# A change to a kernel

A Trainium2 kernel in raw Bass for eight cores. Each change is traced through the code before it is run; then its result is given, and at the end why.

## The inputs

From the reference program:

~~~python
kernel_name = 'mk_sandwich_d1_jaxref_1024_3c224f'
def setup_inputs(seed: int = 0):
    np.random.seed(seed)
    _w = jnp.asarray
    def _L0_attn_setup():
        import jax, jax.numpy as jnp
        import numpy as np
        D_MODEL = 1024
        NUM_HEADS = 16
        D_K = D_MODEL // NUM_HEADS
        key = jax.random.key(seed)
        ks = jax.random.split(key, 9)
        s = 1.0 / np.sqrt(D_MODEL)
        x = jax.random.normal(ks[0], (2, 2048, D_MODEL), dtype=jnp.float32)
        Wq = jax.random.uniform(ks[1], (D_MODEL, D_MODEL), jnp.float32, -s, s)
        bq = jax.random.uniform(ks[2], (D_MODEL,), jnp.float32, -s, s)
        Wk = jax.random.uniform(ks[3], (D_MODEL, D_MODEL), jnp.float32, -s, s)
        bk = jax.random.uniform(ks[4], (D_MODEL,), jnp.float32, -s, s)
        Wv = jax.random.uniform(ks[5], (D_MODEL, D_MODEL), jnp.float32, -s, s)
        bv = jax.random.uniform(ks[6], (D_MODEL,), jnp.float32, -s, s)
        Wo = jax.random.uniform(ks[7], (D_MODEL, D_MODEL), jnp.float32, -s, s)
        bo = jax.random.uniform(ks[8], (D_MODEL,), jnp.float32, -s, s)
        return {'x': x, 'Wq': Wq, 'bq': bq, 'Wk': Wk, 'bk': bk, 'Wv': Wv, 'bv': bv, 'Wo': Wo, 'bo': bo}
    _L0_attn_in = _L0_attn_setup()
    def _L0_ffn_setup():
        import jax, jax.numpy as jnp
        import numpy as np
        DIM = 1024
        HIDDEN = 3072
        SCALE = 1.0 / 127.0
        def _dequant(w_int, dtype):
            return w_int.astype(dtype) * jnp.asarray(SCALE, dtype)
        key = jax.random.key(seed)
        k_x, k_g, k_u, k_d = jax.random.split(key, 4)
        x = jax.random.normal(k_x, (4, 2048, DIM), dtype=jnp.float32)
        w_gate = jax.random.randint(k_g, (HIDDEN, DIM), -127, 128, dtype=jnp.int32)
        w_up = jax.random.randint(k_u, (HIDDEN, DIM), -127, 128, dtype=jnp.int32)
        w_down = jax.random.randint(k_d, (DIM, HIDDEN), -127, 128, dtype=jnp.int32)
        return {'x': x, 'w_gate': w_gate, 'w_up': w_up, 'w_down': w_down}
    _L0_ffn_in = _L0_ffn_setup()
    _d = {
        "L0_attn_x": _L0_attn_in["x"],
        "L0_attn_Wq": _L0_attn_in["Wq"],
        "L0_attn_bq": _L0_attn_in["bq"],
        "L0_attn_Wk": _L0_attn_in["Wk"],
        "L0_attn_bk": _L0_attn_in["bk"],
        "L0_attn_Wv": _L0_attn_in["Wv"],
        "L0_attn_bv": _L0_attn_in["bv"],
        "L0_attn_Wo": _L0_attn_in["Wo"],
        "L0_attn_bo": _L0_attn_in["bo"],
        "L0_ffn_w_gate": _L0_ffn_in["w_gate"],
        "L0_ffn_w_up": _L0_ffn_in["w_up"],
        "L0_ffn_w_down": _L0_ffn_in["w_down"],
    }
    _x0 = _d["L0_attn_x"]
    _d["L0_attn_x"] = jax.random.normal(jax.random.fold_in(jax.random.key(seed), 1), (32, 2048, 1024), dtype=_x0.dtype)
    del _x0
    return _d
~~~

## The kernel

This version passes the check below. Parts that the changes do not touch are left out, as marked.

~~~python
import contextlib
import numpy as np
import concourse.bass as bass
import concourse.mybir as mybir
from concourse.bass_utils import run_bass_kernel_spmd
F32 = mybir.dt.float32
BF16 = mybir.dt.bfloat16
I32 = mybir.dt.int32
AF = mybir.ActivationFunctionType
ALU = mybir.AluOpType
D = 1024
S = 2048
NSEQ = 4
FF = 3072
EPS = 1e-5
QSC = 1.0 / 127.0
NPAIR = 8
NHC = FF // 128
RING = 5
NST = 6
VW = 132
OW = 66
KVW = 2048 + 512 + 16 * VW
NGAP = 128
class Plan:
    def __init__(self, nseq):
        self.nblk = 4 * nseq
        self.items = []
        self.bank = {}
        self.bank_was = {}
        self.bank_now = {}
        self.lnb = {}
        self.lnb_was = {}
        self.lnb_now = {}
        self.of = {}
        self.of_was = {}
        self.of_now = {}
        self.st = {}
        self.st_was = {}
        self.st_now = {}
        self.ring_key = []
        self.ring_no = {}
        self.ring_was = {}
        self.stores_at = {}
        self.res_at = {}
        self.nk = 0
        self.nv = 0
        self.kno = {}
        self.vno = {}
    def add(self, *item):
        self.items.append(item)
        return item
    def take_bank(self, item, b):
        self.bank[item] = b
        self.bank_was[item] = self.bank_now.get(b)
        self.bank_now[b] = item
    def take_st(self, item):
        k = len(self.st) % NST
        self.st[item] = k
        self.st_was[item] = self.st_now.get(k)
        self.st_now[k] = item
def resident(kind, blk):
    return kind in "kvq" and blk <= 4
def make_plan(nseq):
    p = Plan(nseq)
    nblk = p.nblk
    npairs = nblk * NPAIR
    fill = {"banks": [6, 7, 4, 5, 0, 1, 2, 3], "i": 0}
    open_bank = [None]
    def next_bank():
        b = fill["banks"][fill["i"] % len(fill["banks"])]
        fill["i"] += 1
        return next_bank() if b == open_bank[0] else b
    tasks = []
    def pump(n):
        for _ in range(n):
            if not tasks:
                return
            task = tasks.pop(0)
            if next(task["gen"], None) is None:
                task["done"] = True
            else:
                tasks.insert(min(1, len(tasks)), task)
    def start_task(gen):
        task = {"gen": gen, "done": False}
        tasks.append(task)
        return task
    def advance(task):
        made = next(task["gen"], None)
        if made is None:
            task["done"] = True
            tasks.remove(task)
        return made != 0
    def ensure(task):
        while not task["done"]:
            assert advance(task), "a task waits for a tile that is still held"
    units_left = {}
    ring = {"loaded": 0, "released": 0, "free": [None] * RING}
    def load_units():
        while (ring["loaded"] < len(p.ring_key)
               and ring["loaded"] - ring["released"] < RING):
            n = ring["loaded"]
            p.ring_was[n] = ring["free"][n % RING]
            p.add("ring", n)
            ring["loaded"] += 1
    last_res = [None]
    def unit_done(key, item):
        if resident(key[0], key[1]):
            last_res[0] = item
            return
        units_left[key] -= 1
        if units_left[key] == 0:
            ring["free"][p.ring_no[key] % RING] = item
            ring["released"] += 1
            load_units()
    lnb_held = [False] * 3
    lnb_sets = {1: [0, 1, 2], 3: [1, 2]}
    def lnb_free(which):
        free = [sl for sl in lnb_sets[which] if not lnb_held[sl]]
        return free[0] if free else None
    def lnb_take(item, sl):
        lnb_held[sl] = True
        p.lnb[item] = sl
        p.lnb_was[item] = p.lnb_now.get(sl)
    def lnb_give(sl, item):
        lnb_held[sl] = False
        p.lnb_now[sl] = item
    def xin_load(n):
        if n < 4 * nblk:
            p.add("xin", n)
    ln1_tasks = {}
    def ln1_task(blk, t4):
        n = 4 * blk + t4
        if t4 >= 2:
            ensure(ln1_tasks[blk][t4 - 2])
        p.take_st(p.add("ln1a", n))
        yield 1
        while lnb_free(1) is None or (t4 > 0 and not ln1_tasks[blk][t4 - 1]["done"]):
            yield 0
        lnb_take(("ln1b", n), lnb_free(1))
        p.add("ln1b", n)
        xin_load(n + 2)
    def ln1_start(blk):
        for t4 in range(4):
            ln1_tasks[blk][t4] = start_task(ln1_task(blk, t4))
    def tr1(blk, t4):
        def go():
            ensure(ln1_tasks[blk][t4])
            item = ("tr1", 4 * blk + t4)
            p.take_bank(item, next_bank())
            p.add(*item)
            lnb_give(p.lnb[("ln1b", 4 * blk + t4)], item)
        return go, ()
    def kq(kind, blk, oc):
        key = (kind, blk, oc // 2)
        def go():
            item = (kind, blk, oc)
            p.take_bank(item, next_bank())
            unit_done(key, item)
            p.kno[item] = p.nk
            p.nk += 1
            p.add(*item)
        return go, (key,)
    def v(blk, n, t4):
        keys = (("v", blk, 2 * n), ("v", blk, 2 * n + 1))
        def go():
            item = ("v", blk, n, t4)
            p.take_bank(item, next_bank())
            for key in keys:
                unit_done(key, item)
            p.vno[item] = p.nv
            p.nv += 1
            p.add(*item)
        return go, keys
    of_task = [None] * 3
    of_busy = [False] * 3
    of_n = [0]
    def of_take(who):
        sl = of_n[0] % 3
        of_n[0] += 1
        while of_busy[sl]:
            assert advance(of_task[sl]), "a norm cannot go on"
        of_busy[sl] = True
        p.of[who] = sl
        p.of_was[who] = p.of_now.get(sl)
    def of_give(who):
        of_busy[p.of[who]] = False
        p.of_now[p.of[who]] = who
    lno_tasks = {}
    def xr_load(n):
        if n < 4 * nblk:
            p.add("xr", n)
# ... lines 193 to 209 left out
    def o(blk, t4, n):
        keys = (("o", blk, 2 * n), ("o", blk, 2 * n + 1))
        def go():
            item = ("o", blk, t4, n)
            p.take_bank(item, next_bank())
            for key in keys:
                unit_done(key, item)
            who = ("o", 4 * blk + t4)
            if n == 0:
                of_take(who)
            p.add(*item)
            if n == 1:
                lno_tasks[4 * blk + t4] = start_task(lno_task(blk, t4))
                of_task[p.of[who]] = lno_tasks[4 * blk + t4]
        return go, keys
    def tr3(blk, t4):
        def go():
            n = 4 * blk + t4
            ensure(lno_tasks[n])
            p.take_bank(("tr3", n), next_bank())
            p.add("tr3", n)
            lnb_give(p.lnb[("lno4", n)], ("tr3", n))
        return go, ()
    def gu(blk, hc, which):
        key = ("g", blk, hc)
        def go():
            item = ("gu"[which], blk, hc)
            p.take_bank(item, next_bank())
            unit_done(key, item)
            p.add(*item)
        return go, (key,)
    fin_tasks = {}
    def fin_task(blk, t4):
        n = 4 * blk + t4
        p.take_st(p.add("fin1", n))
        yield 1
        p.add("fin2", n)
        of_give(("f", n))
        yield 1
        p.add("fin3", n)
    def d(blk, t4):
        state = {}
        n4 = 4 * blk + t4
        def piece(n, third):
            def go():
                if third == 0:
                    state["b"] = next_bank()
                    p.take_bank(("d", n4, n), state["b"])
                    if n == 0:
                        if t4 >= 2:
                            ensure(fin_tasks[n4 - 2])
                        of_take(("f", n4))
                        p.add("xf", n4)
                open_bank[0] = state["b"] if third < 2 else None
                p.add("d", n4, n, third)
                if third == 2 and n == 1:
                    fin_tasks[n4] = start_task(fin_task(blk, t4))
                    of_task[p.of[("f", n4)]] = fin_tasks[n4]
            return go, ()
        return [piece(n, third) for n in range(2) for third in range(3)]
    def kv_load(P):
        if P < npairs:
            p.stores_at[P] = (p.nk, p.nv)
            p.add("kv", P)
    def tr_a(P):
        p.take_bank(("trA", P), next_bank())
        p.add("trA", P)
    def qk_step(i):
        p.add("qk", i)
    def pv_step(i):
        P = i // 8
        p.add("pv", i)
        if i % 8 == 7:
            kv_load(P + 2)
            p.add("epi", P)
    def t1_list(blk):
        ln1_tasks[blk] = [None] * 4
        return [tr1(blk, t4) for t4 in range(4)]
    def spread(into, extra, lo, hi):
        out = list(into)
        for k in reversed(range(len(extra))):
            out.insert(lo + (k + 1) * (hi - lo) // len(extra), extra[k])
        return out
    def k_list(blk):
        return [kq("k", blk, oc) for oc in range(8)]
    def q_list(blk):
        return [kq("q", blk, oc) for oc in range(8)]
    def v_list(blk):
        return [v(blk, n, t4) for n in range(2) for t4 in range(4)]
    def kv_list(blk):
        return [c for pair in zip(k_list(blk), v_list(blk)) for c in pair]
    pro = t1_list(0) + kv_list(0)
    for blk in range(1, 4):
        pro = spread(pro, t1_list(blk), len(pro) - 8, len(pro))
        if blk == 1:
            pro += q_list(0)
        pro += kv_list(blk)
    pro_end = q_list(1)
    phases = []
    for b in range(nblk):
        late = b >= nblk - 4
        place = {}
        def lay(chunks, g0, g1):
            for k, c in enumerate(chunks):
                place.setdefault(g0 + k * (g1 - g0) // len(chunks), []).append(c)
        gus = [gu(b - 1, hc, which) for hc in range(NHC) for which in range(2)] if b else []
        if b == 0:
            if nblk > 4:
                lay(t1_list(4), 2, 10)
                lay(k_list(4) + v_list(4) + q_list(4), 10, 80)
            lay(q_list(2) + q_list(3), 80, NGAP - 4)
        else:
            front = []
            dl = [d(b - 2, t) for t in range(4)] if b >= 2 else None
            t3 = [tr3(b - 1, t) for t in range(4)]
            if dl:
                front += dl[0]
            for t in range(4):
                front += [o(b - 1, t, n) for n in range(2)]
                if dl and t in (1, 2):
                    front += dl[1][3 * (t - 1):3 * t]
            rest = []
            if dl:
                rest += dl[2] + dl[3]
            if b + 4 < nblk:
                rest += k_list(b + 4) + v_list(b + 4) + q_list(b + 4)
            rest = spread(rest, t3, 4, len(rest)) if rest else t3
            nf = len(front)
            g1 = NGAP - len(gus)
            f0 = 0 if b >= 2 else 3
            lay(front, f0, nf + f0)
            if not late:
                lay(rest, nf, g1)
                lay(gus, g1, NGAP)
            else:
                lay(rest + gus, nf, NGAP)
        if 5 <= b + 5 < nblk:
            lay(t1_list(b + 5), 88, NGAP)
        phases.append(place)
    last = nblk - 1
    post = []
    for t in range(4):
        post += [o(last, t, n) for n in range(2)] + d(last - 1, t)
    post += [tr3(last, t) for t in range(4)]
    post += [gu(last, hc, which) for hc in range(NHC) for which in range(2)]
    for t in range(4):
        post += d(last, t)
    for chunks in [place[g] for place in phases for g in sorted(place)] + [post]:
        for _, keys in chunks:
            for key in keys:
                if resident(key[0], key[1]):
                    continue
                if key not in units_left:
                    units_left[key] = 0
                    p.ring_no[key] = len(p.ring_key)
                    p.ring_key.append(key)
                units_left[key] += 1
    xin_load(0)
# ... lines 368 to 376 left out
    for t4 in range(2):
        pro.pop(0)[0]()
        ensure(ln1_tasks[0][t4 + 2])
    for u in range(4):
        p.add("res", "q", u)
    for n, c in enumerate(pro):
        if n in (2, 30, 50):
            ln1_start(1 + (2, 30, 50).index(n))
        c[0]()
        pump(1)
    kv_load(0)
    kv_load(1)
    lnb_sets[1] = [0]
    if nblk > 4:
        ln1_start(4)
    for c in pro_end:
        c[0]()
        pump(1)
    for k in "kvq":
        for u in range(4):
            p.add("park", k, u)
    late_casts = ([("cast", "o", u) for u in range(4)] + [("cast", "g", u) for u in range(NHC)]
                  + [("castd", u) for u in range(12)])
    fill["banks"] = [6, 7]
    p.attn_was = [p.bank_now.get(b) for b in range(6)]
    late_tr = []
    qk_step(0)
    for b in range(nblk):
        for ss in range(64):
            i = 64 * b + ss
            if i + 1 < 64 * nblk:
                qk_step(i + 1)
            for part in range(2):
                if part == 1:
                    pv_step(i)
                gap = 2 * ss + part
                if gap == 76 and 5 <= b + 5 < nblk:
                    ln1_start(b + 5)
                if b == 0 and gap == 100:
                    load_units()
                    xr_load(0)
                    xr_load(1)
                if late_casts and (gap % 6 == 0 if b else gap < 4 or gap % 6 == 0):
                    item = late_casts.pop(0)
                    p.res_at[item] = last_res[0]
                    p.add(*item)
                if gap % 16 == 2 and i >= 8:
                    late_tr.append(i // 8 - 1)
                if late_tr and open_bank[0] is None:
                    tr_a(late_tr.pop(0))
                for c in phases[b].get(gap, []):
                    c[0]()
                pump(2)
    fill["banks"] = [6, 7, 0, 1, 2, 3]
    for b in range(4):
        p.bank_now[b] = ("scores", b // 2)
    tr_a(npairs - 1)
    for c in post:
        c[0]()
        pump(2)
    while tasks:
        pump(1)
    return p
COUNTS = {
    "tr1": {"fill": 1, "aev": 1}, "k": {"fill": 1, "aev": 1}, "q": {"fill": 1, "aev": 1},
    "v": {"fill": 1, "dev": 1}, "o": {"fill": 1, "dev": 1}, "tr3": {"fill": 1, "dev": 1},
    "g": {"fill": 1, "tanh": 1, "dev": 1}, "u": {"fill": 1, "dev": 1},
    "ln1a": {"bn": 2, "pool": 2}, "ln1b": {"ap": 1},
    "lno1": {"bn": 2, "pool": 3}, "lno2": {"x1": 1}, "lno3": {"bn": 2, "pool": 2},
    "lno4": {"ap": 1}, "fin1": {"bn": 2, "pool": 5}, "fin2": {"fin": 1}, "fin3": {"fin": 1},
    "epi": {"rec": 1, "epi": 1}, "trA": {"fill": 1, "dev": 1},
}
def tally(items):
    now = {}
    at = {}
    for item in items:
        counts = COUNTS.get(item[0], {})
        if item[0] == "d" and item[3] == 2:
            counts = {"fill": 1, "aev": 1}
        for name, n in counts.items():
            now[name] = now.get(name, 0) + n
            at[(name, item)] = now[name]
    return at
class Waits:
    def __init__(self, e):
        self.e = e
        self.seen = {}
    def wait_ge(self, sem, value):
        if self.seen.get(sem.name, 0) < value:
            self.e.wait_ge(sem, value)
            self.seen[sem.name] = value
def build_program(nseq=NSEQ):
    nblk = 4 * nseq
    plan = make_plan(nseq)
    items = plan.items
    at = tally(items)
    nc = bass.Bass("TRN2", target_bir_lowering=False)
    dram = lambda n, shp, d, kind="Internal": nc.dram_tensor(n, shp, d, kind=kind).ap()
    X = dram("x", [nseq * S, D], F32, "ExternalInput")
    OUT = dram("out", [nseq * S, D], F32, "ExternalOutput")
    WSRC = {k: dram("w" + k, [4, 128, 2048], F32, "ExternalInput") for k in "kqvo"}
    WGU = dram("wgu", [NHC, 128, 2048], I32, "ExternalInput")
    WDN = dram("wdn", [128, NHC * D], I32, "ExternalInput")
    BKT = dram("bkt", [128, 8], F32, "ExternalInput")
    BQT = dram("bqt", [128, 8], F32, "ExternalInput")
    BV = dram("bv", [1, D], F32, "ExternalInput")
    BO = dram("bo", [1, D], F32, "ExternalInput")
    WBF = {k: dram("w" + k + "_bf", [4, 128, 2048], BF16) for k in "kqvo"}
    WBF["g"] = dram("wgu_bf", [NHC, 128, 2048], BF16)
    KD = dram("k_d", [nseq * NPAIR, 128, S], BF16)
    VD = dram("v_d", [nseq * NPAIR, 128, 16 * VW], BF16)
    QD = dram("q_d", [nblk * NPAIR, 128, 512], BF16)
    X1D = dram("x1_d", [nseq * S, D], F32)
    es = contextlib.ExitStack()
    sb = lambda n, shp, d: es.enter_context(nc.sbuf_tensor(n, shp, d)).ap()
    sem = lambda n: es.enter_context(nc.semaphore(n))
    wd_t = sb("wd_t", [128, NHC * D], BF16)
    ring = sb("ring", [128, RING * 2048], BF16)
# ... lines 495 to 522 left out
    ps = es.enter_context(nc.psum_tensor("ps", [128, 4096], F32)).ap()
# ... lines 524 to 531 left out
    s_res = {(k, u): sem("res_%s%d" % (k, u)) for k in "kvq" for u in range(4)}
    s_cast = {(k, u): sem("cast_%s%d" % (k, u)) for k in "kvqo" for u in range(4)}
    s_cast.update({("g", u): sem("cast_g%d" % u) for u in range(NHC)})
    s_wd = [sem("wd_loaded%d" % u) for u in range(12)]
    s_ring = [sem("ring_loaded%d" % i) for i in range(RING)]
    s_xin = [sem("x_loaded%d" % i) for i in range(2)]
    s_xr = [sem("xr_loaded%d" % i) for i in range(2)]
# ... lines 539 to 543 left out
    s_kv = [sem("kv_loaded%d" % i) for i in range(2)]
    s_fill = sem("product_made")
    s_qk = sem("scores_made")
    s_pv = sem("values_summed")
    s_exp = sem("exp_made")
    s_aev = sem("act_evacuated")
    s_tanh = sem("tanh_made")
# ... lines 551 to 559 left out
    def wait_bank(w, item):
        was = plan.bank_was[item]
        if was is None:
            return
        if was[0] == "scores":
            w.wait_ge(s_exp, 128 * nblk - 1 + was[1])
        elif was[0] in dve_kinds:
            w.wait_ge(s_dev, at[("dev", was)])
        else:
            w.wait_ge(s_aev, at[("aev", was + (2,) if was[0] == "d" else was)])
    def wait_of(w, who):
        was = plan.of_was[who]
        if was is None:
            return
        if was[0] == "o":
            w.wait_ge(s_x1, at[("x1", ("lno2", was[1]))])
        else:
            w.wait_ge(s_fin, at[("fin", ("fin2", was[1]))])
    def wait_st(w, item):
        was = plan.st_was[item]
        if was is None:
            return
        if was[0] == "ln1a":
            w.wait_ge(s_ap, at[("ap", ("ln1b", was[1]))])
        elif was[0] == "lno1":
            w.wait_ge(s_pool, at[("pool", was)])
        elif was[0] == "lno3":
            w.wait_ge(s_ap, at[("ap", ("lno4", was[1]))])
        else:
            w.wait_ge(s_fin, at[("fin", ("fin3", was[1]))])
    def wait_unit(w, key):
        kind, blk, u = key
        if resident(kind, blk):
            w.wait_ge(s_res[(kind, u)], 16)
        else:
            n = plan.ring_no[key]
            w.wait_ge(s_ring[n % RING], 16 * (n // RING + 1))
    res_col = {"k": 0, "v": 4 * 2048, "q": 8 * 2048}
    def unit_ap(key):
        kind, blk, u = key
        if resident(kind, blk):
            c0 = res_col[kind] + u * 2048
            return wd_t[:, c0:c0 + 2048]
        s0 = (plan.ring_no[key] % RING) * 2048
        return ring[:, s0:s0 + 2048]
    def ln1_fm(blk):
        if 1 <= blk <= 3:
            return h_t[:, (blk - 1) * 4096:blk * 4096]
        return ln1_t
    def of_ap(who):
        sl = plan.of[who]
        return of_t[:, sl * D:(sl + 1) * D]
    stat = lambda item: mv[:, 2 * plan.st[item]:2 * plan.st[item] + 2]
    mean_of = lambda item: mv[:, 2 * plan.st[item]:2 * plan.st[item] + 1]
    var_of = lambda item: mv[:, 2 * plan.st[item] + 1:2 * plan.st[item] + 2]
    ve_of = lambda item: rs[:, 2 * plan.st[item]:2 * plan.st[item] + 1]
    rstd_of = lambda item: rs[:, 2 * plan.st[item] + 1:2 * plan.st[item] + 2]
    half = lambda t, n: t[:, (n % 2) * D:(n % 2 + 1) * D]
    def sync_program(e):
        w = Waits(e)
        e.dma_start(out=bkt, in_=BKT).then_inc(s_bk, 16)
        e.dma_start(out=bqt, in_=BQT).then_inc(s_bq, 16)
        for item in items:
            kind = item[0]
            if kind == "xin":
                n = item[1]
                if n >= 2:
                    w.wait_ge(s_ap, at[("ap", ("ln1b", n - 2))])
                e.dma_start(out=half(xin, n), in_=X[128 * n:128 * n + 128, :]).then_inc(
                    s_xin[n % 2], 16)
            elif kind == "park":
                _, k, u = item
                c0 = res_col[k] + u * 2048
                w.wait_ge(s_res[(k, u)], 16)
                e.dma_start(out=WBF[k][u], in_=wd_t[:, c0:c0 + 2048]).then_inc(
                    s_cast[(k, u)], 16)
            elif kind == "ring":
                n = item[1]
                k, _, u = plan.ring_key[n]
                if plan.ring_was[n] is not None:
                    w.wait_ge(s_fill, at[("fill", plan.ring_was[n])])
                w.wait_ge(s_cast[(k, u)], 16)
                sl = n % RING
                e.dma_start(out=ring[:, sl * 2048:(sl + 1) * 2048], in_=WBF[k][u]).then_inc(
                    s_ring[sl], 16)
            elif kind in ("k", "q"):
                _, blk, oc = item
                sl = plan.kno[item] % 2
                if kind == "k":
                    g = blk % 4
                    dst = KD[(blk // 4) * NPAIR + oc][:, g * 512:(g + 1) * 512]
                else:
                    dst = QD[blk * NPAIR + oc]
                w.wait_ge(s_aev, at[("aev", item)])
                e.dma_start(out=dst, in_=kst[:, sl * 512:(sl + 1) * 512]).then_inc(
                    s_kst[sl], 16)
            elif kind == "v":
                _, blk, n, t4 = item
                sl = plan.vno[item] % 2
                kt = 4 * (blk % 4) + t4
                p0 = (blk // 4) * NPAIR + 4 * n
# ... lines 661 to 664 left out
            elif kind == "kv":
                P = item[1]
# ... lines 667 to 705 left out
        for j in range(2):
            w.wait_ge(s_out[j], 16 * 2 * nblk)
    def tensor_program(e):
        w = Waits(e)
        def transposes(item, slot):
            b = plan.bank[item]
            for c in range(8):
                t = e.transpose(ps_bf[:, 1024 * b + 128 * c:1024 * b + 128 * (c + 1)],
                                lnb[:, slot * D + 128 * c:slot * D + 128 * (c + 1)], ident)
            t.then_inc(s_fill, 1)
        for item in items:
            kind = item[0]
# ... lines 718 to 726 left out
            elif kind in ("k", "q"):
# ... lines 728 to 733 left out
                for di in range(8):
                    o0 = (oc % 2) * 1024 + di * 128
                    t = e.matmul(bank(plan.bank[item]), u[:, o0:o0 + 128],
                                 fm[:, di * 512:(di + 1) * 512], start=(di == 0), stop=(di == 7))
                t.then_inc(s_fill, 1)
            elif kind == "v":
                _, blk, n, t4 = item
# ... lines 741 to 746 left out
                for di in range(8):
                    u, d0 = unit_ap(keys[di // 4]), (di % 4) * 512
                    t = e.matmul(bank(plan.bank[item]),
                                 fm[:, di * 512 + t4 * 128:di * 512 + (t4 + 1) * 128],
                                 u[:, d0:d0 + 512], start=(di == 0), stop=(di == 7))
                t.then_inc(s_fill, 1)
            elif kind == "o":
                _, blk, t4, n = item
# ... lines 755 to 759 left out
                for di in range(8):
                    u, d0 = unit_ap(keys[di // 4]), (di % 4) * 512
                    a0 = (blk % 2) * 4096 + di * 512 + t4 * 128
                    t = e.matmul(bank(plan.bank[item]), attn_t[:, a0:a0 + 128],
                                 u[:, d0:d0 + 512], start=(di == 0), stop=(di == 7))
                t.then_inc(s_fill, 1)
            elif kind in ("g", "u"):
                _, blk, hc = item
# ... lines 768 to 772 left out
                for di in range(8):
                    t = e.matmul(bank(plan.bank[item]), u[:, c0 + di * 128:c0 + di * 128 + 128],
                                 ln3_t[:, di * 512:(di + 1) * 512],
                                 start=(di == 0), stop=(di == 7))
                t.then_inc(s_fill, 1)
            elif kind == "d":
                _, n4, n, third = item
                blk, t4 = n4 // 4, n4 % 4
                if third == 0:
                    w.wait_ge(s_dev, at[("dev", ("u", blk, NHC - 1))])
                    for u in range(12):
                        w.wait_ge(s_wd[u], 16)
# ... lines 785 to 790 left out
                if third == 2:
                    t.then_inc(s_fill, 1)
            elif kind == "qk":
                i = item[1]
                P = i // 8
                base = (P % 2) * KVW
                w.wait_ge(s_kv[P % 2], 48 * (P // 2 + 1))
                for j in range(2):
                    kt = 2 * (i % 8) + j
                    if i >= 1:
                        w.wait_ge(s_exp, 2 * (i - 1) + j + 1)
                    else:
                        for b in (2 * j, 2 * j + 1):
                            was = plan.attn_was[b]
                            if was[0] in dve_kinds:
                                w.wait_ge(s_dev, at[("dev", was)])
                            else:
                                w.wait_ge(s_aev, at[("aev", was)])
                    for hd in range(2):
# ... lines 810 to 814 left out
            elif kind == "pv":
                i = item[1]
                P = i // 8
                base = (P % 2) * KVW + 2560
                for j in range(2):
                    kt = 2 * (i % 8) + j
                    sl = (2 * i + j) % 4
                    w.wait_ge(s_exp, 2 * i + j + 1)
                    if kt == 0 and P > 0:
                        w.wait_ge(s_epi, P)
                    for hd in range(2):
                        if kt == 0 and P == 0:
                            was = plan.attn_was[4 + hd]
                            if was[0] in dve_kinds:
                                w.wait_ge(s_dev, at[("dev", was)])
                            else:
                                w.wait_ge(s_aev, at[("aev", was)])
                        va = base + kt * VW + OW * hd
                        for qt in range(4):
                            e0 = sl * 1024 + hd * 512 + qt * 128
                            o0 = 2048 + 512 * hd + OW * qt
                            t = e.matmul(ps[:, o0:o0 + 65], e_t[:, e0:e0 + 128],
                                         kv_t[:, va:va + 65], start=(kt == 0 and qt == 0),
                                         stop=(kt == 15), skip_group_check=True)
                    t.then_inc(s_pv, 1)
            elif kind == "trA":
                P = item[1]
# ... lines 842 to 844 left out
                for qt in range(4):
                    c0 = (P % 2) * 512 + 128 * qt
                    t = e.transpose(ps_bf[:, 1024 * b + 128 * qt:1024 * b + 128 * (qt + 1)],
                                    at_t[:, c0:c0 + 128], ident)
                t.then_inc(s_fill, 1)
    def scalar_program(e):
        w = Waits(e)
        for item in items:
            kind = item[0]
            if kind == "tr1":
                n = item[1]
                blk, t4 = n // 4, n % 4
                b = plan.bank[item]
                w.wait_ge(s_fill, at[("fill", item)])
                if blk == 4:
                    w.wait_ge(s_fill, at[("fill", ("q", 0, 7))])
                elif blk > 4:
                    w.wait_ge(s_fill, at[("fill", ("q", blk - 1, 7))])
                e.activation(
                    ln1_fm(blk).rearrange("p (c t) -> p c t", t=512)[:, :, 128 * t4:128 * t4 + 128],
                    ps_bf[:, 1024 * b:1024 * (b + 1)].rearrange("p (c t) -> p c t", t=128),
                    AF.Copy).then_inc(s_aev, 1)
            elif kind in ("k", "q"):
                oc = item[2]
                m = plan.kno[item]
                sl = m % 2
                w.wait_ge(s_fill, at[("fill", item)])
                w.wait_ge(s_bk, 16)
                w.wait_ge(s_bq, 16)
                if m >= 2:
                    w.wait_ge(s_kst[sl], 16 * (m // 2))
                e.activation(kst[:, sl * 512:(sl + 1) * 512], bank(plan.bank[item]), AF.Identity,
                             bias=(bkt if kind == "k" else bqt)[:, oc:oc + 1]).then_inc(s_aev, 1)
            elif kind == "g":
                _, blk, hc = item
                sl = hc % 2
                w.wait_ge(s_fill, at[("fill", item)])
                was = ("u", blk, hc - 2) if hc >= 2 else ("u", blk - 1, NHC - 2 + hc)
                if ("dev", was) in at:
                    w.wait_ge(s_dev, at[("dev", was)])
                e.activation(th_t[:, sl * 512:(sl + 1) * 512], bank(plan.bank[item]), AF.Tanh,
                             scale=0.5 * QSC).then_inc(s_tanh, 1)
            elif kind == "d" and item[3] == 2:
                _, n4, n, _ = item
                w.wait_ge(s_fill, at[("fill", item)])
                wait_of(w, ("f", n4))
                e.activation(of_ap(("f", n4))[:, n * 512:(n + 1) * 512],
                             bank(plan.bank[item[:3]]), AF.Copy).then_inc(s_aev, 1)
            elif kind == "qk":
                i = item[1]
                for j in range(2):
# ... lines 896 to 899 left out
                    e.activation(e_t[:, sl * 1024:(sl + 1) * 1024],
                                 ps[:, 1024 * j:1024 * (j + 1)], AF.Exp,
                                 scale=0.125).then_inc(s_exp, 1)
    def vector_program(e):
        w = Waits(e)
        def statistics(item, src):
            k = plan.st[item]
            wait_st(w, item)
            e.bn_stats(bst[:, 12 * k:12 * k + 6], src[:, 0:512])
            e.bn_stats(bst[:, 12 * k + 6:12 * k + 12], src[:, 512:1024]).then_inc(s_bn, 1)
            w.wait_ge(s_bn, at[("bn", item)] - 1)
            e.bn_aggr(stat(item), bst[:, 12 * k:12 * k + 12].rearrange(
                "p (g x) -> p g x", x=6)).then_inc(s_bn, 1)
# ... lines 913 to 916 left out
        for item in items:
# ... lines 918 to 922 left out
            elif kind == "ln1b":
# ... lines 924 to 927 left out
                if plan.lnb_was[item] is not None:
                    w.wait_ge(s_fill, at[("fill", plan.lnb_was[item])])
                e.tensor_scalar(lnb[:, sl * D:(sl + 1) * D], half(xin, n), mean_of(st),
                                rstd_of(st), ALU.subtract, ALU.mult).then_inc(s_ap, 1)
            elif kind == "v":
                n = item[2]
                m = plan.vno[item]
                sl = m % 2
                w.wait_ge(s_fill, at[("fill", item)])
                w.wait_ge(s_bv, 16)
                w.wait_ge(s_const, 3)
# ... lines 939 to 945 left out
            elif kind == "o":
                _, blk, t4, n = item
                who = ("o", 4 * blk + t4)
                w.wait_ge(s_fill, at[("fill", item)])
                w.wait_ge(s_bo, 16)
                wait_of(w, who)
# ... lines 952 to 968 left out
            elif kind == "lno4":
# ... lines 970 to 973 left out
                if plan.lnb_was[item] is not None:
                    w.wait_ge(s_fill, at[("fill", plan.lnb_was[item])])
                e.tensor_scalar(lnb[:, sl * D:(sl + 1) * D], half(xr, n), mean_of(st),
                                rstd_of(st), ALU.subtract, ALU.mult).then_inc(s_ap, 1)
            elif kind == "tr3":
                n = item[1]
                blk, t4 = n // 4, n % 4
                b = plan.bank[item]
                w.wait_ge(s_fill, at[("fill", item)])
                if blk > 0:
                    w.wait_ge(s_fill, at[("fill", ("u", blk - 1, NHC - 1))])
                e.tensor_copy(
                    ln3_t.rearrange("p (c t) -> p c t", t=512)[:, :, 128 * t4:128 * t4 + 128],
# ... lines 987 to 994 left out
            elif kind == "u":
                _, blk, hc = item
                w.wait_ge(s_fill, at[("fill", item)])
                w.wait_ge(s_dev, at[("dev", ("g", blk, hc))])
                if blk == 0:
                    for b in range(1, 4):
                        w.wait_ge(s_fill, at[("fill", ("q", b, 7))])
                else:
                    w.wait_ge(s_fill, at[("fill", ("d", 4 * blk - 1, 1, 2))])
                sl = hc % 2
                e.scalar_tensor_tensor(h_t[:, hc * 512:(hc + 1) * 512],
                                       th_t[:, sl * 512:(sl + 1) * 512], 0.5 * QSC * QSC,
                                       bank(plan.bank[item]), ALU.mult, ALU.mult).then_inc(s_dev, 1)
            elif kind == "epi":
                P = item[1]
# ... lines 1010 to 1015 left out
                if P >= 2:
                    w.wait_ge(s_fill, at[("fill", ("trA", P - 2))])
                dst = at_t[:, (P % 2) * 512:(P % 2 + 1) * 512].rearrange(
                    "p (q h c) -> p h q c", h=2, c=64)
# ... lines 1020 to 1022 left out
            elif kind == "trA":
                P = item[1]
                blk, pr = P // NPAIR, P % NPAIR
                b = plan.bank[item]
                w.wait_ge(s_fill, at[("fill", item)])
                if blk >= 2:
                    w.wait_ge(s_fill, at[("fill", ("o", blk - 2, 3, 1))])
                a0 = (blk % 2) * 4096 + pr * 512
                e.tensor_copy(attn_t[:, a0:a0 + 512],
# ... lines 1032 to 1042 left out
            elif kind == "fin3":
                n = item[1]
                w.wait_ge(s_fin, at[("fin", ("fin2", n))])
                w.wait_ge(s_pool, at[("pool", ("fin1", n))])
                e.tensor_scalar(half(xf, n), half(xf, n), mean_of(("fin1", n)), None,
                                ALU.subtract).then_inc(s_fin, 1)
    def gpsimd_program(e):
        w = Waits(e)
        def rstd(item, scale, first):
            w.wait_ge(s_bn, at[("bn", item)])
            w.wait_ge(s_const, 2)
            e.tensor_scalar(ve_of(item), var_of(item), scale, EPS, ALU.mult,
                            ALU.add).then_inc(s_pool, 1)
            w.wait_ge(s_pool, first)
            e.tensor_tensor(rstd_of(item), ve_of(item), nhalf, ALU.pow).then_inc(s_pool, 1)
        e.iota(iot_p, [[0, 128]], channel_multiplier=1,
               allow_small_or_imprecise_dtypes=True).then_inc(s_iota, 1)
        e.iota(iot_c, [[1, 128]], channel_multiplier=0,
               allow_small_or_imprecise_dtypes=True).then_inc(s_iota, 1)
        for item in items:
            kind = item[0]
            if kind == "res":
                _, k, u = item
                c0 = res_col[k] + u * 2048
                e.dma_start(out=wd_t[:, c0:c0 + 2048], in_=WSRC[k][u]).then_inc(s_res[(k, u)], 16)
            elif kind == "vobias":
                e.dma_start(out=bvb, in_=BV.broadcast_to([128, D])).then_inc(s_bv, 16)
                e.dma_start(out=bob, in_=BO.broadcast_to([128, D])).then_inc(s_bo, 16)
            elif kind == "cast":
                _, k, u = item
                src = WGU[u] if k == "g" else WSRC[k][u]
                e.dma_start(out=WBF[k][u], in_=src).then_inc(s_cast[(k, u)], 16)
            elif kind == "castd":
                u = item[1]
                w.wait_ge(s_fill, at[("fill", plan.res_at[item])])
                for k in "kvq":
                    for i in range(4):
                        w.wait_ge(s_cast[(k, i)], 16)
                e.dma_start(out=wd_t[:, u * 2048:(u + 1) * 2048],
                            in_=WDN[:, u * 2048:(u + 1) * 2048]).then_inc(s_wd[u], 16)
            elif kind in ("ln1a", "lno3"):
                rstd(item, 1.0, at[("pool", item)] - 1)
            elif kind == "lno1":
                n = item[1]
                rstd(item, 1.0, at[("pool", item)] - 2)
                w.wait_ge(s_pool, at[("pool", item)] - 1)
                e.tensor_tensor(mrk[:, n % 16:n % 16 + 1], mean_of(item), rstd_of(item),
                                ALU.mult).then_inc(s_pool, 1)
            elif kind == "fin1":
                n = item[1]
                last = at[("pool", item)]
                rstd(item, QSC * QSC, last - 4)
                w.wait_ge(s_pool, last - 3)
                e.tensor_scalar(ve_of(item), rstd_of(item), QSC, None,
                                ALU.mult).then_inc(s_pool, 1)
                w.wait_ge(s_pool, last - 2)
# ... lines 1099 to 1112 left out
def host_maps(x, Wq, bq, Wk, bk, Wv, bv, Wo, bo, w_gate, w_up, w_down, ncores=8, nseq=NSEQ):
    f = lambda a: np.asarray(a, dtype=np.float32)
    c = np.ascontiguousarray
    def col_units(w):
        return c(f(w).reshape(8, 128, 4, 2, 128).transpose(2, 1, 3, 0, 4).reshape(4, 128, 2048))
    def row_units(w):
        return c(f(w).reshape(2, 4, 128, 2, 512).transpose(3, 0, 2, 1, 4).reshape(4, 128, 2048))
    g = np.asarray(w_gate, dtype=np.int32).reshape(NHC, 128, 8, 128).transpose(0, 3, 2, 1)
    u = np.asarray(w_up, dtype=np.int32).reshape(NHC, 128, 8, 128).transpose(0, 3, 2, 1)
    gu = c(np.stack([g, u], axis=2).reshape(NHC, 128, 2048))
    dn = c(np.asarray(w_down, dtype=np.int32).reshape(D, NHC, 128).transpose(2, 1, 0)
           .reshape(128, NHC * D))
    base = dict(
        wk=col_units(Wk), wq=col_units(Wq), wv=row_units(Wv), wo=row_units(Wo),
        wgu=gu, wdn=dn,
        bkt=c(f(bk).reshape(8, 128).T), bqt=c(f(bq).reshape(8, 128).T),
        bv=c(f(bv).reshape(1, D)), bo=c(f(bo).reshape(1, D)))
    x = f(x)
    maps = []
    for i in range(ncores):
        m = dict(base)
        m["x"] = c(x[nseq * i:nseq * (i + 1)].reshape(nseq * S, D))
        maps.append(m)
    return maps
_NC_CACHE = None
def kernel(L0_attn_x, L0_attn_Wq, L0_attn_bq, L0_attn_Wk, L0_attn_bk,
# ... lines 1139 to 1141 left out
    if _NC_CACHE is None:
        _NC_CACHE = build_program()
# ... lines 1144 to 1151 left out
~~~

## The check

Each version is built for the chip and then run in the instruction-level simulator with its race detector on. The run must end, and the outputs must be finite and agree with the reference within bounds. A version can fail by a data race, a semaphore race, a deadlock, NaN or inf, wrong values, a read of memory that it has not written, or a refusal by the build. The simulator fills memory that was never written with NaN and refuses most reads of bytes that still belong to an earlier tile.

## Change 1, to the kernel above

~~~diff
--- before.py
+++ after.py
@@ -41,8 +41,10 @@
         self.ring_key = []
         self.ring_no = {}
         self.ring_was = {}
+        self.ring_slot = {}
         self.stores_at = {}
         self.res_at = {}
+        self.cast_step = {}
         self.nk = 0
         self.nv = 0
         self.kno = {}
@@ -95,12 +97,13 @@
         while not task["done"]:
             assert advance(task), "a task waits for a tile that is still held"
     units_left = {}
-    ring = {"loaded": 0, "released": 0, "free": [None] * RING}
+    ring = {"loaded": 0, "free": [(sl, None) for sl in range(RING)], "uses": [0] * RING}
     def load_units():
-        while (ring["loaded"] < len(p.ring_key)
-               and ring["loaded"] - ring["released"] < RING):
+        while ring["loaded"] < len(p.ring_key) and ring["free"]:
             n = ring["loaded"]
-            p.ring_was[n] = ring["free"][n % RING]
+            sl, p.ring_was[n] = ring["free"].pop(0)
+            ring["uses"][sl] += 1
+            p.ring_slot[n] = (sl, ring["uses"][sl])
             p.add("ring", n)
             ring["loaded"] += 1
     last_res = [None]
@@ -110,8 +113,7 @@
             return
         units_left[key] -= 1
         if units_left[key] == 0:
-            ring["free"][p.ring_no[key] % RING] = item
-            ring["released"] += 1
+            ring["free"].append((p.ring_slot[p.ring_no[key]][0], item))
             load_units()
     lnb_held = [False] * 3
     lnb_sets = {1: [0, 1, 2], 3: [1, 2]}
@@ -307,44 +309,40 @@
     pro_end = q_list(1)
     phases = []
     for b in range(nblk):
-        late = b >= nblk - 4
         place = {}
         def lay(chunks, g0, g1):
             for k, c in enumerate(chunks):
                 place.setdefault(g0 + k * (g1 - g0) // len(chunks), []).append(c)
-        gus = [gu(b - 1, hc, which) for hc in range(NHC) for which in range(2)] if b else []
         if b == 0:
-            if nblk > 4:
-                lay(t1_list(4), 2, 10)
-                lay(k_list(4) + v_list(4) + q_list(4), 10, 80)
+            lay(t1_list(4), 2, 10)
+            lay(k_list(4) + v_list(4) + q_list(4), 10, 80)
             lay(q_list(2) + q_list(3), 80, NGAP - 4)
         else:
-            front = []
-            dl = [d(b - 2, t) for t in range(4)] if b >= 2 else None
+            gus = [gu(b - 1, hc, which) for hc in range(NHC) for which in range(2)]
+            ol = [[o(b - 1, t, n) for n in range(2)] for t in range(4)]
             t3 = [tr3(b - 1, t) for t in range(4)]
-            if dl:
-                front += dl[0]
+            proj = k_list(b + 4) + v_list(b + 4) + q_list(b + 4) if b + 4 < nblk else []
+            for k, c in enumerate(proj):
+                place[4 * k] = [c]
+            free = [g for g in range(NGAP) if g not in place]
+            if b >= 2:
+                dl = [d(b - 2, t) for t in range(4)]
+                main = (dl[0] + ol[0] + dl[1][:3] + ol[1] + dl[1][3:] + ol[2] + dl[2][:3]
+                        + ol[3] + dl[2][3:] + dl[3])
+                n0 = len(main) - 1
+                lay_at = [free[k * len(free) // 80] for k in range(80)]
+            else:
+                main = ol[0] + ol[1] + ol[2] + ol[3]
+                n0 = len(main) + 4
+                lay_at = ([free[2 + 2 * k] for k in range(8)]
+                          + [free[24 + k * (len(free) - 24) // 48] for k in range(48)])
+            main = main + gus
+            for c, g in zip(main, lay_at):
+                place.setdefault(g, []).append(c)
             for t in range(4):
-                front += [o(b - 1, t, n) for n in range(2)]
-                if dl and t in (1, 2):
-                    front += dl[1][3 * (t - 1):3 * t]
-            rest = []
-            if dl:
-                rest += dl[2] + dl[3]
-            if b + 4 < nblk:
-                rest += k_list(b + 4) + v_list(b + 4) + q_list(b + 4)
-            rest = spread(rest, t3, 4, len(rest)) if rest else t3
-            nf = len(front)
-            g1 = NGAP - len(gus)
-            f0 = 0 if b >= 2 else 3
-            lay(front, f0, nf + f0)
-            if not late:
-                lay(rest, nf, g1)
-                lay(gus, g1, NGAP)
-            else:
-                lay(rest + gus, nf, NGAP)
+                place.setdefault(lay_at[min(n0, len(main) - 48) - 7 + 2 * t], []).append(t3[t])
         if 5 <= b + 5 < nblk:
-            lay(t1_list(b + 5), 88, NGAP)
+            lay(t1_list(b + 5), 104, NGAP)
         phases.append(place)
     last = nblk - 1
     post = []
@@ -392,9 +390,7 @@
     for c in pro_end:
         c[0]()
         pump(1)
-    for k in "kvq":
-        for u in range(4):
-            p.add("park", k, u)
+    parks = [("park", k, u) for k in "kvq" for u in range(4)]
     late_casts = ([("cast", "o", u) for u in range(4)] + [("cast", "g", u) for u in range(NHC)]
                   + [("castd", u) for u in range(12)])
     fill["banks"] = [6, 7]
@@ -410,16 +406,19 @@
                 if part == 1:
                     pv_step(i)
                 gap = 2 * ss + part
-                if gap == 76 and 5 <= b + 5 < nblk:
+                if gap == 90 and 5 <= b + 5 < nblk:
                     ln1_start(b + 5)
-                if b == 0 and gap == 100:
+                if b == 0 and gap == 104:
                     load_units()
                     xr_load(0)
                     xr_load(1)
                 if late_casts and (gap % 6 == 0 if b else gap < 4 or gap % 6 == 0):
                     item = late_casts.pop(0)
                     p.res_at[item] = last_res[0]
+                    p.cast_step[item] = i
                     p.add(*item)
+                if parks and gap % 8 == 6:
+                    p.add(*parks.pop(0))
                 if gap % 16 == 2 and i >= 8:
                     late_tr.append(i // 8 - 1)
                 if late_tr and open_bank[0] is None:
@@ -592,15 +591,15 @@
         if resident(kind, blk):
             w.wait_ge(s_res[(kind, u)], 16)
         else:
-            n = plan.ring_no[key]
-            w.wait_ge(s_ring[n % RING], 16 * (n // RING + 1))
+            sl, use = plan.ring_slot[plan.ring_no[key]]
+            w.wait_ge(s_ring[sl], 16 * use)
     res_col = {"k": 0, "v": 4 * 2048, "q": 8 * 2048}
     def unit_ap(key):
         kind, blk, u = key
         if resident(kind, blk):
             c0 = res_col[kind] + u * 2048
             return wd_t[:, c0:c0 + 2048]
-        s0 = (plan.ring_no[key] % RING) * 2048
+        s0 = plan.ring_slot[plan.ring_no[key]][0] * 2048
         return ring[:, s0:s0 + 2048]
     def ln1_fm(blk):
         if 1 <= blk <= 3:
@@ -639,7 +638,7 @@
                 if plan.ring_was[n] is not None:
                     w.wait_ge(s_fill, at[("fill", plan.ring_was[n])])
                 w.wait_ge(s_cast[(k, u)], 16)
-                sl = n % RING
+                sl = plan.ring_slot[n][0]
                 e.dma_start(out=ring[:, sl * 2048:(sl + 1) * 2048], in_=WBF[k][u]).then_inc(
                     s_ring[sl], 16)
             elif kind in ("k", "q"):
@@ -1071,9 +1070,12 @@
             elif kind == "cast":
                 _, k, u = item
                 src = WGU[u] if k == "g" else WSRC[k][u]
+                if plan.cast_step[item] > 0:
+                    w.wait_ge(s_exp, 2 * plan.cast_step[item])
                 e.dma_start(out=WBF[k][u], in_=src).then_inc(s_cast[(k, u)], 16)
             elif kind == "castd":
                 u = item[1]
+                w.wait_ge(s_exp, 2 * plan.cast_step[item])
                 w.wait_ge(s_fill, at[("fill", plan.res_at[item])])
                 for k in "kvq":
                     for i in range(4):
~~~

### Trace

1. The diff, in order.
   - `Plan`: new `ring_slot` (unit number to slot and use count) and `cast_step`.
   - `load_units`/`unit_done`: slots come from a first-in-first-out free list, no longer `n % RING`; touches `ring` and `s_ring`.
   - Phase layout: `proj` (k, v, q of block b+4) at every fourth gap; d, o and g/u over the other gaps; tr3 between; `t1_list(b + 5)` from gap 104.
   - Parks: one per `gap % 8 == 6`, no longer a block before attention.
   - `ln1_start` at gap 90, first ring load at gap 104.
   - `wait_unit`, `unit_ap` and the sync ring branch take the slot and use from `ring_slot`.
   - `cast` and `castd` DMAs wait on `s_exp` at `2 * cast_step`.

2. Ring bookkeeping. At the start `free` holds (0,None)…(4,None), so units 0..4 get slots 0..4 with use 1. A release appends (slot, item); the next load pops it, records `ring_was`, and raises `uses[sl]`. The reader waits `16 * use` on `s_ring[sl]`. Can two loads of one slot be in flight together, so that the count is met early? The second load waits `s_fill >= at[("fill", plan.ring_was[n])]`, whose matmuls themselves read the unit after its load. So increments on a slot are serial. This closes for the mapping itself.

3. Can `p.ring_slot[p.ring_no[key]]` be missing when the plan is built? It is looked up only when `units_left[key] == 0`, the last use. So the plan can place a first use before the load item without any complaint. Whether a load always precedes the first use now depends on the layout, which needs a count.

4. Layout for b = 2 (nblk = 4 * 4 = 16, and b + 4 = 6 < 16). `proj` has 8 k, 8 v and 8 q chunks at gaps 0, 4, …, 92: k at 0..28, v at 32..60, q at 64..92. `free` has 128 − 24 = 104 gaps, with free[j] = 4*(j//3) + 1 + j%3 in that range. `main` has 24 d + 8 o + 48 g/u = 80 chunks, at `free[k * 104 // 80]`.

5. Indices of o in `main`: dl[0] 0..5, ol[0] 6,7, dl[1][:3] 8..10, ol[1] 11,12, dl[1][3:] 13..15, ol[2] 16,17, dl[2][:3] 18..20, ol[3] 21,22.
   - index 6: 624//80 = 7, free[7] = gap 10.
   - index 7: 728//80 = 9, free[9] = gap 13.
   - index 21: 2184//80 = 27, free[27] = gap 37.
   - index 22: 2288//80 = 28, free[28] = gap 38.
   
   Each o unit is used for all four t4 (`keys = (("o", blk, 2 * n), ("o", blk, 2 * n + 1))`). So units o0 and o1 are held until the chunk at gap 37, o2 and o3 until gap 38.

6. Unit order by first use in this phase: k0 (gap 0), k1 (8), o0,o1 (10), o2,o3 (13), k2 (16), k3 (24), v0,v1 (32). Blocks 6 and up are not resident (`blk <= 4`), and o never is, so all of them go through the five slots. d and tr3 take no unit. All units of the previous phase come earlier in the order and are released by their last chunk there.

7. The ring by hand, entering with five slots free for this phase: k0, k1, o0, o1, o2 loaded.
   - gap 4, k chunk 1: releases k0, loads o3.
   - gap 12: releases k1, loads k2.
   - gap 20: releases k2, loads k3.
   - gap 28: releases k3, loads v0.
   - Slots now hold o0, o1, o2, o3, v0: all five. No release until gap 37.
   - gap 32: `v(6, 0, 0)` needs `("v", 6, 0)` and `("v", 6, 1)`. v1 has no slot.
   - gap 37: `o(1, 3, 0)` releases o0 and o1; v1 takes o0's slot with `ring_was` equal to `("o", 1, 3, 0)`.

   Could a v chunk release v0 sooner? v0 has four uses, gaps 32, 36, 40, 44; its last is after gap 37. So no.

8. Does execution follow that order? The tensor program walks `items`; the v item of gap 32 stands before the o item of gap 37. Its matmuls for di 4..7 read `unit_ap(keys[di // 4])`, that is v1. The lines that hold its waits are left out, but `wait_unit` is defined to wait `w.wait_ge(s_ring[sl], 16 * use)` for such a unit. The v1 load on the sync queue first executes `w.wait_ge(s_fill, at[("fill", plan.ring_was[n])])`, the fill count of `("o", 1, 3, 0)`. That increment is attached to a matmul that the tensor queue reaches only after the v. The tensor engine waits for sync and sync for the tensor engine: a cycle. The Trainium skill's page on debugging hangs names an unsatisfiable set of semaphore waits as a cause of hangs. No timing avoids it.

9. Does b = 1 already stop? There `lay_at` puts the eight o chunks at free[2], free[4], …, free[16], gaps 3..22. The o units are gone before v at gap 32, and beside them only one k unit is needed at a time: five in all. So b = 1 goes through its o and k chunks, and the first cycle is in b = 2.

10. Parks and casts, briefly. Twelve parks at gaps 6..94 of b = 0 read `wd_t`; `castd` overwrites `wd_t` only after `s_cast` of k, v, q. First ring loads are at gap 104, after the last park. `cast_step` waits are on `2 * i`, exps of steps before i, which do not depend on the cast. No cycle from these.

11. `t1_list(b + 5)` at gap 104 onwards writes `ln1_t`; `w.wait_ge(s_fill, at[("fill", ("q", blk - 1, 7))])` covers the q chunk at gap 92. u waits the last d of the preceding block, which stands at main index 31, before g/u from 32. tr3 at indices 24..30 follows ol[3]. These hold.

12. Forecast: the plan builds, since nothing in it checks that a unit is loaded before use, and the run stops in the third attention block, where four o units and two v units are needed from five slots. This is certain on every schedule, and no earlier fault was found. Deadlock.

Verdict before the run: it deadlocks (chance of passing: 4 in 100).

### Result

The version deadlocked.

~~~text
DeadlockException: Deadlock detected!
simulate(): machine quiescent with 5 timeline(s) still parked — deadlock:
  Core 0: DVE waits for PE, PE waits for SP, SP waits for DVE.
  Core 0: DVE is stuck at I-44089 (EventSemaphore, just before kernel.py:943): product_made (Sem191) is 267 and must be >= 268. PE I-9062 (Matmult, kernel.py:748) would add 1, but comes 9 instructions after I-9053, where PE is stuck; 1396 more instructions would add to it.
  Core 0: PE is stuck at I-9053 (EventSemaphore, just before kernel.py:748): ring_loaded3 (Sem173) is 144 and must be >= 160. SP I-726 (DMACopy, kernel.py:642) would add 16, but comes 5 instructions after I-721, where SP is stuck; 105 more instructions would add to it.
  Core 0: SP is stuck at I-721 (EventSemaphore, just before kernel.py:662): dve_evacuated (Sem197) is 131 and must be >= 132. DVE I-44091 (TensorTensor, kernel.py:943) would add 1, but comes 2 instructions after I-44089, where DVE is stuck; 1084 more instructions would add to it.
  Core 0: ACT is stuck at I-50349 (EventSemaphore, just before kernel.py:899): scores_made (Sem192) is 292 and must be >= 293. PE I-9090 (Matmult, kernel.py:810) would add 1, but comes 37 instructions after I-9053, where PE is stuck; 1755 more instructions would add to it.
  Core 0: PL is stuck at I-57846 (EventSemaphore, just before kernel.py:1053): statistics_made (Sem200) is 88 and must be >= 90. DVE I-44104 (BNStats, kernel.py:908) would add 1, but comes 15 instructions after I-44089, where DVE is stuck; 423 more instructions would add to it.
~~~

## Trying a fix

Steps 7 and 8 found it: product 268 is v(6, 0, 0), which PE holds for `ring_loaded3` at 160. SP stands earlier than step 8 said, at that v's store, needing `dve_evacuated` 132. The repair ends two o units before gap 32 by moving `ol[3]` ahead of `dl[2]`.

~~~diff
--- before.py
+++ after.py
@@ -328,6 +328,6 @@
             if b >= 2:
                 dl = [d(b - 2, t) for t in range(4)]
-                main = (dl[0] + ol[0] + dl[1][:3] + ol[1] + dl[1][3:] + ol[2] + dl[2][:3]
-                        + ol[3] + dl[2][3:] + dl[3])
+                main = (dl[0] + ol[0] + dl[1][:3] + ol[1] + dl[1][3:] + ol[2] + ol[3]
+                        + dl[2] + dl[3])
                 n0 = len(main) - 1
                 lay_at = [free[k * len(free) // 80] for k in range(80)]
~~~

`ol[3]` moves to indices 18 and 19, gaps 31 and 33. At gap 32 only o2, o3, v0 and v1 are live, four of five slots; the earlier peak is four o units and one k. The `of` order changes: o3 now takes the slot of d1, which ends at index 15. The norm lines left out and the later phases, never yet run, remain the risk, but tr3 keeps its indices. Chance of passing: 85 in 100.

The patched version passed the check.

The run confirms that the patch cures the fault: at gap 32 two `o` units are gone and two `v` units fit beside the other two. The patched version was not run on a chip. It adds no wait and gives up only the first half of `dl[2]` between `ol[2]` and `ol[3]`. The forecast's worry over the left-out norm lines did not come true. A larger `RING` is another place, if SBUF has room.

## Why change 1 failed

The deciding rule comes from the code: every engine walks `items` in order, so a unit's `ring` item must stand before its first use, and at most `RING` units may be live at once. `load_units` does not enforce this against the order of the chunks.

The earlier kernel laid o in `front`, before any `v` chunk of the projections. The cycle lies in semaphores and queue order, so a chip would hang too (not run).

The trace in hindsight. The forecast was right, by the right cause. Steps 4 to 7 decided it.

Step 8 is false where it says "The tensor engine waits for sync and sync for the tensor engine": the cycle runs PE, SP, DVE, and the `s_fill` wait it quotes is not reached. The `v` waits and store lines are left out there; the message confirms them.

Step 11 is false for b = 1: "tr3 at indices 24..30" holds from b = 2; for b = 1 they are 1, 3, 5 and 7. Its "main index 31" and "g/u from 32" also hold only from b = 2: b = 1 lays no d chunk, and its g/u start at index 8. Its "q chunk at gap 92" holds from b = 1; in b = 0 that chunk is at gap 77.

The conclusion of step 9 is borne out: b = 1 was passed.

To carry over. When work that draws on a fixed ring of slots is re-interleaved, count the units held at each chunk's first use, multi-unit chunks included, and check that every load item, and the item whose product frees its slot, precedes that use in the shared order.
